# A change to a kernel

A Trainium2 kernel in raw Bass. Each change is traced through the code before it is run; then its result is given, and at the end why.

## The inputs

From the reference program:

~~~python
kernel_name = 'mk_decoder_preln_d2_seqx_r4_38a69a'
~~~

The reference program's inputs, by name, type and shape:

~~~text
x: float32 [8, 256, 256]
ctx_768: float32 [8, 256, 192]
L0_attn_Wq: float32 [4, 256, 256]
L0_attn_bq: float32 [4, 256]
L0_attn_Wk: float32 [4, 256, 256]
L0_attn_bk: float32 [4, 256]
L0_attn_Wv: float32 [4, 256, 256]
L0_attn_bv: float32 [4, 256]
L0_attn_Wo: float32 [4, 256, 256]
L0_attn_bo: float32 [4, 256]
L0_attn_W1: float32 [4, 256, 1024]
L0_attn_b1: float32 [4, 1024]
L0_attn_W2: float32 [4, 1024, 256]
L0_attn_b2: float32 [4, 256]
L0_attn_g1: float32 [4, 256]
L0_attn_be1: float32 [4, 256]
L0_attn_g2: float32 [4, 256]
L0_attn_be2: float32 [4, 256]
L0_attn_gf: float32 [256]
L0_attn_bef: float32 [256]
L0_xattn_Wv: float32 [128, 256]
L0_xattn_bv: float32 [128]
L0_xattn_Wt: float32 [128, 192]
L0_xattn_bt: float32 [128]
L0_ffn_gate_w: float32 [256, 8]
L0_ffn_w0: float32 [256, 256]
L0_ffn_b0: float32 [256]
L0_ffn_w1: float32 [256, 256]
L0_ffn_b1: float32 [256]
L1_attn_in_proj_w: float32 [1024, 256]
L1_attn_in_proj_b: float32 [1024]
L1_attn_conv_w: float32 [512, 1, 4]
L1_attn_conv_b: float32 [512]
L1_attn_x_proj_w: float32 [96, 512]
L1_attn_dt_proj_w: float32 [512, 64]
L1_attn_dt_proj_b: float32 [512]
L1_attn_out_proj_w: float32 [256, 512]
L1_attn_out_proj_b: float32 [256]
L1_attn_A_log: float32 [512, 16]
L1_attn_D: float32 [512]
L1_xattn_Wq: float32 [256, 512]
L1_xattn_Wk: float32 [192, 512]
L1_xattn_Wv: float32 [192, 512]
L1_xattn_Wo: float32 [512, 256]
L1_xattn_bo: float32 [256]
L1_ffn_Wr: float32 [256, 8]
L1_ffn_br: float32 [8]
L1_ffn_W1: float32 [8, 256, 1024]
L1_ffn_b1: float32 [8, 1024]
L1_ffn_W2: float32 [8, 1024, 256]
L1_ffn_b2: float32 [8, 256]
~~~

## The kernel

This version passes the check below. Parts that the changes do not touch are left out, as marked.

~~~python
import numpy as np
import concourse.bass as bass
from concourse import mybir
from contextlib import ExitStack
F32 = mybir.dt.float32
BF16 = mybir.dt.bfloat16
I32 = mybir.dt.int32
I16 = mybir.dt.int16
ALU = mybir.AluOpType
ACT = mybir.ActivationFunctionType
AX = mybir.AxisListType.X
P = 128
B, S, D = 8, 256, 256
N = B * S
NT = N // P
KC = D // P
PAIRS = B // 2
TT = 4
W = TT * P
L, H, HD, FF = 4, 16, 16, 1024
FM = FF // P
# ... lines 22 to 26 left out
IC = DI // P
NG = 2
UNITS = NS // NG * IC
QH, QD = 8, 64
QI = QH * QD
QC = QI // P
NE, EF, CAP = 8, 1024, N * 2 // 8
# ... lines 34 to 38 left out
SCALE = QD ** -0.5
# ... lines 40 to 46 stand in the diff
VALUE_COPIES = (0, 1, 6, 8)
LAST_SLOTS = (9, 12, 15, 18, 21, 24, 27, 30)
HEAD = "AAAAAAVVAAVVVVVAA"
HEAD_A, HEAD_V = HEAD.count("A"), HEAD.count("V")
LATE, LATE_X = 10, 2
# ... lines 52 to 56 left out
C_ALL = C_LOWER + NE * NE
# ... lines 58 to 73 left out
class Steps:
    def __init__(self, eng, sem):
        self.eng, self.sem, self.base, self.n = eng, sem, 0, 0
    def loop(self, it, per):
        self.enter()
        self.per = per
        self.at(it * per)
    def enter(self):
        self.start = self.base + self.n
    def at(self, done):
        self.base, self.n = self.start + done, 0
    def end_loop(self, times):
        assert self.n == self.per, (self.n, self.per)
        self.base, self.n = self.start + times * self.per, 0
    def mark(self, ins):
        self.n += 1
        ins.then_inc(self.sem, 1)
        return self.base + self.n
    def passed(self, count):
        self.eng.wait_ge(self.sem, count)
    def after(self, ins):
        self.passed(self.mark(ins))
    def apart(self, ins):
        self.n += 1
        ins.then_inc(self.sem, 1)
        hold(self.eng, self.sem, self.base + self.n)
def hold(eng, sem, value):
    eng.wait_ge(sem, value)
    eng.sem_inc(HELD[0], 1)
# ... lines 103 to 126 left out
        self.lone, self.score, self.tr, self.rows, self.out, self.av = lone, score, tr, out[0], out[1], av
class Arena:
    def __init__(self, tile, at):
        self.tile, self.at, self.top = tile, at, at
# ... lines 131 to 139 left out
def decoder(nc, t, out):
    ctx = ExitStack()
    def sem(name):
        return ctx.enter_context(nc.semaphore(name))
    ts = bass.ts
# ... lines 145 to 147 left out
    xst = keep(NT, D)
    hst = keep(NT, D)
    const = keep(C_ALL)
    stats, mv, ve, rstd = keep(TT, 6), keep(TT, 2), keep(TT), keep(TT)
# ... lines 152 to 158 left out
    wq, wk, wv, wo = a(KC, D), a(KC, D), a(KC, D), a(KC, D)
    qf, kf, kE, kO = a(KC, W), a(KC, W), a(KC, W), a(KC, W)
    hT = a(KC, W)
    vecs = a(7, D)
    w1, w2 = a(KC, FF), a(FM, D)
    qkb, qkb1 = a(2 * KC), a(2 * KC)
    b1 = a(FM)
# ... lines 166 to 170 left out
    reach, rden = expq[:, 0:KC, :], expq[:, KC:2 * KC, :]
# ... lines 172 to 188 left out
    r_gf, r_bef, r_out, r_xo = (rows2[:, i * D:(i + 1) * D] for i in range(4))
# ... lines 190 to 203 left out
        first = 0 if p is None else PAIRS - 2
# ... lines 205 to 209 left out
    zs, xs, dt, dtx = a(IC, W), a(IC, W), a(IC, W), a(IC, W)
    dtr_bc, more = a(W), a(W)
# ... lines 212 to 214 left out
    late = a.at
    Bs, Cs = zip(*((a(NG, W), a(NG, W)) for _ in range(2)))
    units_at = a.at
    dA, uh = [a(NG, W) for _ in range(2)], [a(NG, W) for _ in range(2)]
    dA.append(a(NG, W))
    uh.append(uh_2)
# ... lines 221 to 229 stand in the diff
    ctxN = a(W)
    a_top = a.at
    assert layers_top <= ctxN_at
    a = Arena(const, C_BD)
# ... lines 234 to 238 left out
    cnt, sel, top = a(NT, NE), a(NT, NE), [a(NT, NE) for _ in range(2)]
    picked, before, rank = a(NT, NE), a(NT, NE), a(NT, NE)
    lt, rk, base, over = ([a(NT) for _ in range(2)] for _ in range(4))
    tags = [a(NT, 2) for _ in range(2)]
# ... lines 243 to 248 stand in the diff
    b1e, b2e = [a(EF // P) for _ in range(2)], [a(D) for _ in range(2)]
    xg, xgT, gTe, ye = [a(TT, D) for _ in range(2)], a(KC, W), a(EF // P, W), [a(TT, D) for _ in range(2)]
    assert a.at <= ARENA, a.at
    rows_to = nc.dram_tensor("rows_to_experts", (NE * CAP, D), F32, kind="Internal").ap()
    bc_rows = nc.dram_tensor("bc_rows", (BC, W), F32, kind="Internal").ap()
    tags_to = nc.dram_tensor("tags_to_experts", (NE * CAP, 2), F32, kind="Internal").ap()
    pa = [ctx.enter_context(nc.psum_tensor(f"pa{i}", [P, 512], F32)) for i in range(4)]
    pt = [ctx.enter_context(nc.psum_tensor(f"pt{i}", [P, 512], F32)) for i in range(2)]
    po = [ctx.enter_context(nc.psum_tensor(f"po{i}", [P, 512], F32)) for i in range(2)]
# ... lines 258 to 260 left out
    def cross_banks(p, n):
        if p is None and n is None:
            return CrossBanks(True, lone_score, lone_tr, (lone_out, lone_out), (bank_av, pa[1]))
        return CrossBanks(False, (bank_score, bank_score), (bank_tr, bank_tr), (bank_tr, bank_score), (bank_av, bank_av))
# ... lines 265 to 274 stand in the diff
    ytr_done, ytr_out = sem("ytr_done"), sem("ytr_out")
# ... lines 276 to 279 left out
    reach_ready, den_done, den_out = sem("reach_ready"), sem("den_done"), sem("den_out")
    wo_done, r1_ready, y_ready, yb_ready = sem("wo_done"), sem("r1_ready"), sem("y_ready"), sem("yb_ready")
    up_done, gelu_ready, down_done, down_out = sem("up_done"), sem("gelu_ready"), sem("down_done"), sem("down_out")
    zero_ready, zeroed = sem("zero_ready"), sem("zeroed")
# ... lines 284 to 290 stand in the diff
    v2_done, v2_out = sem("v2_done"), sem("v2_out")
    proj_added = sem("proj_added")
    in_done, in_out, conv_ready, xs_ready, xp_done, xp_out = (
        sem(n) for n in ("in_done", "in_out", "conv_ready", "xs_ready", "xp_done", "xp_out"))
# ... lines 295 to 297 left out
        sem(n) for n in ("da_ready", "scan_done", "hc_ready", "ysum_done", "yg_ready", "proj_done"))
    s2_done, nm_ready, pexp_ready = (sem(n) for n in ("s2_done", "nm_ready", "pexp_ready"))
    pT_done, pT_out, av2_done, at2_ready, wo2_done = (sem(n) for n in ("pT_done", "pT_out", "av2_done", "at2_ready", "wo2_done"))
    route_done, wo2_out = sem("route_done"), sem("wo2_out")
# ... lines 302 to 313 stand in the diff
    LAST = L * PAIRS
# ... lines 315 to 317 left out
    W2_IN, CROSS_W_IN = 16 * 13, 16 * 6
    GROUPS = PAIRS + 4 * L * PAIRS + PAIRS
    def row(i, n):
        return vecs[:, i, :].unsqueeze(1).broadcast_to([P, n, D])
    def two(tile, s):
        return tile[:, 2 * s:2 * s + 2, :]
# ... lines 324 to 337 stand in the diff
            after(kf_ready, KC)
            sp.dma_start(qkb, t["qk_bias"][l]).then_inc(qkv_w_in, 16)
            after(vaug_ready, 2)
            after(xb_ready, 1)
            sp.dma_start(vecs[:, V_BV:V_G1, :], t["rows"][l, V_BV:V_G1].partition_broadcast(P)).then_inc(bvo_in, 16)
            after(wo_done, 2)
            sp.dma_start(wo, t["L0_attn_Wo"][l].rearrange("(k p) n -> p k n", p=P)).then_inc(wo_in, 16)
            after(y_ready, 2)
            sp.dma_start(vecs[:, V_G1:V_B2, :], t["rows"][l, V_G1:V_B2].partition_broadcast(P)).then_inc(ln1_in, 16)
            after(gelu_ready, FM)
            sp.dma_start(w1, t["L0_attn_W1"][l].rearrange("(k p) n -> p k n", p=P)).then_inc(w1_in, 16)
# ... lines 349 to 358 stand in the diff
        sp.dma_start(tags_to, t["tags"]).then_inc(tags_set, 16)
        for dst, name in ((w_sv, "sim_wv"), (w_gate, "gate"), (w_pair, "pair_w"), (w_in, "ssm_in"), (w_xp, "ssm_xp"),
                          (w_out, "ssm_out"), (w_r, "L1_ffn_Wr")):
            sp.dma_start(dst, t[name].rearrange("(k p) n -> p k n", p=P)).then_inc(w_in_2, 16)
        sp.dma_start(w_st[:, 0, :], t["sim_wt"][0:P, :]).then_inc(w_in_2, 16)
        sp.dma_start(w_st[DTR:P, 1, :], t["sim_wt"][P:CT, :]).then_inc(w_in_2, 16)
        for dst, name in ((w_dt, "ssm_dt"), (cols, "cols"), (acol, "a_log")):
# ... lines 366 to 372 stand in the diff
        context(0, ctxN, ctxN_more, ctxn_in)
        sp.wait_ge(h_ready, LAYERS_DONE)
        for dst, name in ((w_q, "L1_xattn_Wq"), (w_o, "L1_xattn_Wo")):
            sp.dma_start(dst, t[name].rearrange("(k p) n -> p k n", p=P)).then_inc(w_cross_in, 16)
        for dst, name in ((w_k, "L1_xattn_Wk"), (w_v, "L1_xattn_Wv")):
# ... lines 378 to 402 left out
        def expert_weights(e, j):
            sp.dma_start(w1e[j], t["L1_ffn_W1"][e].rearrange("(k p) n -> p k n", p=P)).then_inc(we_in[j], 16)
            sp.dma_start(b1e[j], t["b1e_cols"][e]).then_inc(we_in[j], 16)
            sp.dma_start(w2e[j], t["L1_ffn_W2"][e].rearrange("(m p) n -> p m n", p=P)).then_inc(we_in[j], 16)
            sp.dma_start(b2e[j], t["L1_ffn_b2"][e].partition_broadcast(P)).then_inc(we_in[j], 16)
        def expert_rows(e, j):
# ... lines 409 to 415 stand in the diff
            expert_weights(j, j)
        sp.dma_start(out[N:N + CAP, :].rearrange("(t p) d -> p t d", p=P), xst[:, 0:TT, :]).then_inc(out_done, 16)
# ... lines 418 to 432 left out
    def _(pool):
        step = Steps(pool, pool_step)
        def deviations(n, c, k):
            hold(pool, var_ready, n)
            step.apart(nc.gpsimd.tensor_scalar(ve[:, c:c + k], mv[:, c:c + k, 1], LN_EPS, None, ALU.add))
# ... lines 438 to 452 stand in the diff
                la, p = attn
            if after is not None:
                hold(pool, h_ready, 2 * n + 4)
                hold(pool, ht_done, 2 * n + 2)
                nc.gpsimd.tensor_copy(hbuf, hst[:, ts(after, TT), :]).then_inc(hbuf_ready, 1)
            if ffn:
                groups = 4 * m if end is None else 4 * m + end
# ... lines 460 to 463 left out
            if ffn:
# ... lines 465 to 467 left out
                for s in range(2):
                    hold(pool, y_ready, 2 * m + s + 1)
                    nc.gpsimd.tensor_tensor(two(yb, s), two(y, s), row(V_B2, 2), ALU.add).then_inc(yb_ready, 1)
            if attn:
                hold(pool, bvo_in, 16 * la + 16)
# ... lines 473 to 478 stand in the diff
                    deviations(PAIRS + groups + 3, 0, TT)
                    more = 1
# ... lines 481 to 503 left out
        def send_rows(first, end, places):
# ... lines 505 to 507 left out
            for i in range(first, end):
                if places == 1:
                    pool.wait_ge(av2_done, 16 * (PAIRS - 1) + i + 5)
                for k in range(2):
# ... lines 512 to 530 stand in the diff
                if p is None:
                    pool.sem_inc(xf_kept, 1)
                else:
                    nc.gpsimd.tensor_copy(hst[:, ts(q, TT), :], xr).then_inc(xf_kept, 1)
# ... lines 535 to 542 left out
        for i in range(NT):
            for k in range(2):
                nc.gpsimd.indirect_dma_start(
# ... lines 546 to 552 stand in the diff
            pool.wait_ge(slot_rows_ready, e + 1)
            for i in range(TT):
                pool.wait_ge(ye_ready[j], TT * (e // 2) + i + 1)
# ... lines 556 to 563 stand in the diff
            m = n - 1
            def input_evacuated(n, k):
                act.wait_ge(ht_done, 2 * n + k + 1)
                nc.scalar.copy(hT[:, k, :], po[k][:, :]).then_inc(ht_out, 1)
# ... lines 568 to 593 left out
            def scores_copied(s):
                block = 3 * s + 1
                if block >= SLOTS // 4:
                    act.wait_ge(av_done, BLOCKS * n + block - SLOTS // 4 + 1)
# ... lines 598 to 608 stand in the diff
        attention_and_ffn(act, layer)
        a_ = nc.scalar.activation
# ... lines 611 to 634 left out
        step = Steps(act, act_step)
# ... lines 636 to 641 left out
        def mixer(p, q, n, head_alone=False):
# ... lines 643 to 689 left out
            def x_half(c):
                act.wait_ge(in_done, 8 * n + c + 1)
                a_(xpad[:, c, :, 3:3 + S], x_banks[c][:, :].rearrange("p (s t) -> p s t", s=2), ACT.Identity,
                   bias=in_b[:, c:c + 1]).then_inc(in_out, 1)
            def z_half(c):
                act.wait_ge(in_done, 8 * n + IC + c + 1)
                a_(zs[:, c, :], z_banks[c][:, :], ACT.Silu, bias=in_b[:, IC + c:IC + c + 1]).then_inc(in_out, 1)
# ... lines 697 to 708 stand in the diff
                g, c = i // IC, i % IC
# ... lines 710 to 738 left out
            def cross(i):
                if i % 2 == 0 and 1 <= i // 2 <= 16:
                    u = i // 2 - 1
                    tile, h0 = u // 4, 4 * (u % 4 // 2) + u % 2
                    act.wait_ge(nm_ready, 16 * q + u + 1)
# ... lines 744 to 750 stand in the diff
                    value_out(VALUE_COPIES.index(i))
# ... lines 752 to 821 left out
            routed = LATE_X if q is not None and n is not None else 0
# ... lines 823 to 829 left out
            if p is not None:
                for k in range(4) if n is not None else ():
                    late(routed + k, kT[:, k, :], late_banks[k])
                for s in range(2):
                    late(routed + 4 + s, xnT[:, :, s * S:(s + 1) * S], late_banks[s])
            if n is not None:
                step.at(ACT_STEPS * n)
# ... lines 837 to 889 stand in the diff
                last = v.bn_stats(out=stats[:, i, :], in_=hst[:, pair * TT + i, :])
            step.apart(last)
# ... lines 892 to 894 left out
        def end_added(pair, group):
            dve.wait_ge(rstd_ready, group)
            rows, old = hst[:, ts(pair, TT), :], xst[:, ts(pair, TT), :]
# ... lines 898 to 903 left out
        def layer(n, attn, ffn, end, after, head=None):
# ... lines 905 to 941 left out
            if attn:
# ... lines 943 to 965 left out
                for s in range(2):
                    dve.wait_ge(v_done, 2 * n + s + 1)
                    for i in range(2):
                        last = v.tensor_tensor(vpad[:, 2 * s + i, :].rearrange("p (h e) -> p h e", h=H)[:, :, 0:HD],
# ... lines 970 to 978 stand in the diff
                    dve.wait_ge(av_done, BLOCKS * n + block - SLOTS // 4 + 1)
                for g in range(4):
                    dve.wait_ge(sc_done, 4 * (BLOCKS * n + block) + g + 1)
                    v.tensor_tensor(scm[:, (4 * block + g) % SLOTS, :, :], pa[g][:, :].rearrange("p (h q) -> p h q", h=4),
                                    tri.unsqueeze(1).broadcast_to([P, 4, P]), ALU.mult).then_inc(scm_ready, 1)
            def divide(s):
                dve.wait_ge(av_done, BLOCKS * n + 3 * s + 3)
                v.tensor_tensor(attT[:, :, s * S:(s + 1) * S], pt[s][:, :].rearrange("p (k t) -> p k t", k=KC),
                                rden[:, :, s * S:(s + 1) * S], ALU.mult).then_inc(att_ready, 1)
# ... lines 988 to 996 left out
            if head is not None:
# ... lines 998 to 1011 left out
                assert step.n == FFN_STEPS + END_STEPS + HEAD_ALONE, step.n
# ... lines 1013 to 1018 stand in the diff
                end_added(end, PAIRS + 4 * m + ended + 3)
            if ffn:
# ... lines 1021 to 1113 left out
        def mixer(p, q, n, head_alone=False):
# ... lines 1115 to 1126 left out
            def wide(r, n):
                return r.unsqueeze(1).broadcast_to([P, n, r.shape[1]])
            def rows_of(pair):
                return [xst[:, bass.ds(pair * TT + i, 1), :].rearrange("p a d -> p (a d)") for i in range(TT)]
# ... lines 1131 to 1145 left out
            def inverse(count, norm):
                dve.wait_ge(head_a, HEAD_A * n + count)
                step.after(v.tensor_scalar(norm, norm, NORM_MIN, None, ALU.max))
                step.after(v.reciprocal(norm, norm))
# ... lines 1150 to 1179 left out
            def head(i):
# ... lines 1181 to 1216 left out
                if i == 22:
                    scaled(head_groups[2], rows_of(n), xnt).then_inc(xn_ready, 1)
            if head_alone:
                return head
            def cross(i):
# ... lines 1222 to 1229 stand in the diff
                    step.after(v.reciprocal(sm[:, tile, :], sm[:, tile, :]))
                    v.tensor_tensor(at2.rearrange("p (h d) -> p h d", h=QH), at.av[tile % 2][:, :].rearrange("p (h d) -> p h d", h=QH),
                                    sm[:, tile, :].unsqueeze(2).broadcast_to([P, QH, QD]), ALU.mult).then_inc(at2_ready, 1)
                if i % 8 == 3 + drain and i >= 11 + drain:
# ... lines 1234 to 1241 stand in the diff
                if c == 0:
# ... lines 1243 to 1261 left out
            def convolved(c):
                dve.wait_ge(in_out, 8 * n + c + 1)
                dst = xs[:, c, :].rearrange("p (s t) -> p s t", s=2)
                for tap in range(KCONV):
                    at = KCONV - 1 - tap
                    src, w_tap = xpad[:, c, :, at:at + S], cw[:, c, at:at + 1]
# ... lines 1268 to 1274 left out
            def step_sizes():
                halves = [slice(0, IC // 2), slice(IC // 2, IC)]
# ... lines 1277 to 1288 stand in the diff
                    v.tensor_tensor(dt[:, half], dt[:, half], soft_l[:, half], ALU.add).then_inc(dt_ready, 1)
                    dve.wait_ge(dt_ready, 2 * n + k + 1)
                    v.tensor_tensor(dtx[:, half], dt[:, half], xs[:, half], ALU.mult).then_inc(dtx_ready, 1)
# ... lines 1292 to 1310 left out
            if n is not None:
# ... lines 1312 to 1314 left out
                if first:
# ... lines 1316 to 1334 stand in the diff
                scaled(tail_group + 1, rows, xnt).then_inc(xn_ready, 1)
            if q is not None:
                statistics(rows_of(q))
# ... lines 1338 to 1360 left out
        chosen(NT - TT, NT)
# ... lines 1362 to 1369 stand in the diff
                def evicted(s):
                    dve.wait_ge(down3_done[j], 2 * q + s + 1)
                    v.tensor_tensor(two(ye[j], s), po[s][:, :].rearrange("p (t d) -> p t d", t=2),
                                    b2e[j].unsqueeze(1).broadcast_to([P, 2, D]), ALU.add).then_inc(down3_out[j], 1)
                def rows_of_slots():
                    dve.wait_ge(tags_in[j], 16 * q + 16)
                    v.tensor_scalar(slot_rows[j], slot_tags[j][:, :, 0], 0.0, None, ALU.add).then_inc(slot_rows_ready, 1)
                def gated(s):
                    dve.wait_ge(down3_out[j], 2 * q + s + 1)
                    for i in (2 * s, 2 * s + 1):
                        v.tensor_scalar(ye[j][:, i, :], ye[j][:, i, :], slot_tags[j][:, i, 1:2], None, ALU.mult).then_inc(ye_ready[j], 1)
                if first and j == 0:
                    evicted(0)
                    evicted(1)
                    rows_of_slots()
                    gated(0)
                    gated(1)
                else:
                    rows_of_slots()
                    for s in range(2):
# ... lines 1390 to 1397 stand in the diff
        def transposed(dst, src):
            return nc.tensor.transpose(dst, src, ident)
        pe.wait_ge(const_in, 16)
        def layer(n, attn, ffn, end, after):
            m = n - 1
            def scores(block):
                s, part = block // 3, block % 3
                keys_of, rows_of = 2 * s + part // 2, 2 * s + (part + 1) // 2
# ... lines 1406 to 1610 left out
        def kept_busy(bank, count):
            for _ in range(count):
                mm(bank[:, :], ident, last_kT[:, 0, :], start=True, stop=True)
        def mixer(p, q, n, head_alone=False):
# ... lines 1615 to 1710 left out
            def scores2(u, banks=at.score, keys=last_kT if at.lone else kT):
                tile, j, e = u // 4, u % 4 // 2, u % 2
                if u > ahead:
# ... lines 1714 to 1719 stand in the diff
                last.then_inc(s2_done, 1)
# ... lines 1721 to 1933 left out
            if p is not None:
                for m in range(4):
                    if n is None and m == 3:
                        pe.wait_ge(late_out, late_base + LATE - 2)
                        scores2(0, lone_score, last_kT)
# ... lines 1939 to 1944 stand in the diff
# ... lines 1945 to 1947 left out
            if p is not None:
                pe.wait_ge(late_out, late_base + LATE + (LATE_X if q is not None else 0))
# ... lines 1950 to 1985 stand in the diff
    c = np.ascontiguousarray
    rows = [f["L0_attn_" + n] for n in ("bv", "bo", "g1", "be1", "b2", "g2", "be2")]
# ... lines 1988 to 2030 left out
~~~

## The check

Each version is built for the chip and then run in the instruction-level simulator with its race detector on. The run must end, and the outputs must be finite and agree with the reference within bounds. A version can fail by a data race, a semaphore race, a deadlock, NaN or inf, wrong values, a read of memory that it has not written, or a refusal by the build. The simulator fills memory that was never written with NaN and refuses most reads of bytes that still belong to an earlier tile.

## Change 1, to the kernel above

~~~diff
--- before.py
+++ after.py
@@ -40,7 +40,7 @@
 ATTN_STEPS, FFN_STEPS = 4, 12
 BLOCKS, SLOTS = 6, 12
 END_STEPS, HEAD_ALONE = 5, 28
-HEAD_STEPS, TAIL_STEPS, CROSS_STEPS = 47, 5, 22
+HEAD_STEPS, TAIL_STEPS, CROSS_STEPS = 45, 5, 5
 ACT_STEPS = 2 * UNITS
 CROSS_SLOTS = 38
 ROUTED_EARLY = 36
@@ -221,9 +221,9 @@
     def chunks_at(at):
         return arena[:, at:at + IC * W].rearrange("p (c t) -> p c t", c=IC)
     xpad = arena[:, units_at:units_at + IC * 2 * (S + KCONV - 1)].rearrange("p (c s t) -> p c s t", c=IC, s=2)
-    soft_e, soft_l, soft_d, soft_r = chunks_at(units_at), chunks_at(units_at + IC * W), dtx, chunks_at(late + 2 * NG * W)
+    soft_e, soft_l, soft_d = chunks_at(units_at), chunks_at(units_at + IC * W), dtx
     qT, kT, vv = a(QC, W), a(QC, W), a(TT, QI)
-    mx, nm, sm = a(4, 2), a(4, 2), a(TT, QH)
+    nm, sm = a(4, 2), a(TT, QH)
     pexp, pT = [a(2, S) for _ in range(2)], [a(4, P) for _ in range(2)]
     at2, at2T = a(QI), a(QC, P)
     ctxN_at = a.at
@@ -243,6 +243,7 @@
     gate = [one[:, :, 1] for one in tags]
     gexp = a(NT)
     into = [a(NT).bitcast(I32) for _ in range(2)]
+    last_base = a(TT, D)
     slot_tags, slot_rows = [a(TT, 2) for _ in range(2)], [a(TT).bitcast(I32) for _ in range(2)]
     weights_at = a.at
     w1e, w2e = [a(KC, EF) for _ in range(2)], [a(EF // P, D) for _ in range(2)]
@@ -265,10 +266,12 @@
     value_banks, route_banks, route_bank = (po[1], po[1], po[0], po[0]), (pa[2], pa[3]), pa[2]
     lone_score, lone_tr, lone_out = (pt[1], pt[0]), (po[0], pa[3]), pa[2]
     dt_banks, late_banks = (pa[3], pa[0], pa[1], pa[2]), (po[0], po[1], pt[0], pt[1])
+    last_banks = (po[0], po[1], pa[0], pa[1])
     const_in, x_in = sem("const_in"), [sem(f"x_in{p}") for p in range(PAIRS)]
     qkv_w_in, wo_in, w1_in, w2_in = sem("qkv_w_in"), sem("wo_in"), sem("w1_in"), sem("w2_in")
     bvo_in, ln1_in, ln2_in = sem("bvo_in"), sem("ln1_in"), sem("ln2_in")
     dve_step, pool_step, act_step = sem("dve_step"), sem("pool_step"), sem("act_step")
+    first_step = sem("first_step")
     var_ready, rstd_ready = sem("var_ready"), sem("rstd_ready")
     h_ready, hbuf_ready, xb_ready = sem("h_ready"), sem("hbuf_ready"), sem("xb_ready")
     ht_done, ht_out = sem("ht_done"), sem("ht_out")
@@ -284,7 +287,7 @@
     out_done = sem("out_done")
     w_cross_in = sem("w_cross_in")
     w_in_2, ctx_in, a_exp, a_ready = sem("w_in_2"), sem("ctx_in"), sem("a_exp"), sem("a_ready")
-    xn_ready, xc_ready, xf_kept = sem("xn_ready"), sem("xc_ready"), sem("xf_kept")
+    xn_ready, xf_kept = sem("xn_ready"), sem("xf_kept")
     ctxn_in, head_done, head_a, head_v = sem("ctxn_in"), sem("head_done"), sem("head_a"), sem("head_v")
     ge_ready, sil_ready = sem("ge_ready"), sem("sil_ready")
     late_done, late_out, tail_tr = sem("late_done"), sem("late_out"), sem("tail_tr")
@@ -302,12 +305,14 @@
     u_ready, dtx_ready = sem("u_ready"), sem("dtx_ready")
     at2T_done, at2T_out = sem("at2T_done"), sem("at2T_out")
     xr_ready = sem("xr_ready")
+    r_out_added, r_xo_added = sem("r_out_added"), sem("r_xo_added")
     soft_e_ready, soft_u_ready, abs_ready, relu_ready = sem("soft_e_ready"), sem("soft_u_ready"), sem("abs_ready"), sem("relu_ready")
     logits_ready, sel_ready, rank_done, lt_ready, gexp_ready, places_ready = (
         sem(n) for n in ("logits_ready", "sel_ready", "rank_done", "lt_ready", "gexp_ready", "places_ready"))
     scattered, tr3_done, tr3_out, up3_done, gelu3_ready = (sem(n) for n in ("scattered", "tr3_done", "tr3_out", "up3_done", "gelu3_ready"))
     we_in, xg_in, down3_done, ye_ready, ye_added = ([sem(f"{n}{j}") for j in range(2)] for n in ("we_in", "xg_in", "down3_done", "ye_ready", "ye_added"))
     down3_out, tags_in = ([sem(f"{n}{j}") for j in range(2)] for n in ("down3_out", "tags_in"))
+    last_base_in, last_base_ready, last_down_done = sem("last_base_in"), sem("last_base_ready"), sem("last_down_done")
     tokens_in, tags_set, tags_ready, tags_sent, slot_rows_ready = sem("tokens_in"), sem("tags_set"), sem("tags_ready"), sem("tags_sent"), sem("slot_rows_ready")
     HELD[0] = sem("held")
     V_BV, V_BO, V_G1, V_BE1, V_B2, V_G2, V_BE2 = range(7)
@@ -324,14 +329,31 @@
     block = ctx.enter_context(nc.Block())
     @block.sync
     def _(sp):
-        sp.dma_start(const, t["consts"]).then_inc(const_in, 16)
-        for p in range(PAIRS):
+        def rows_in_pair(p):
             sp.dma_start(xst[:, TT * p:TT * p + TT, :],
                          t["x"][p * W:(p + 1) * W, :].rearrange("(t p) d -> p t d", p=P)).then_inc(x_in[p], 16)
-        def layer_weights(l, first):
+        def square(tile, name, l, done):
+            sp.dma_start(tile, t[name][l].rearrange("(k p) n -> p k n", p=P)).then_inc(done, 16)
+        def first_weights():
+            rows_in_pair(0)
+            sp.dma_start(const, t["consts"]).then_inc(const_in, 16)
+            square(wq, "L0_attn_Wq", 0, qkv_w_in)
+            sp.dma_start(qkb, t["qk_bias"][0]).then_inc(qkv_w_in, 16)
+            square(wk, "L0_attn_Wk", 0, qkv_w_in)
+            square(wv, "L0_attn_Wv", 0, qkv_w_in)
+            rows_in_pair(1)
+            sp.dma_start(vecs[:, V_BV:V_G1, :], t["rows"][0, V_BV:V_G1].partition_broadcast(P)).then_inc(bvo_in, 16)
+            rows_in_pair(2)
+            rows_in_pair(3)
+            square(wo, "L0_attn_Wo", 0, wo_in)
+            square(w1, "L0_attn_W1", 0, w1_in)
+            sp.dma_start(b1, t["b1_cols"][0]).then_inc(w1_in, 16)
+            sp.dma_start(vecs[:, V_G1:V_B2, :], t["rows"][0, V_G1:V_B2].partition_broadcast(P)).then_inc(ln1_in, 16)
+            sp.dma_start(w2, t["L0_attn_W2"][0].rearrange("(m p) n -> p m n", p=P)).then_inc(w2_in, 16)
+            sp.dma_start(vecs[:, V_B2:, :], t["rows"][0, V_B2:].partition_broadcast(P)).then_inc(ln2_in, 16)
+        def layer_weights(l):
             def after(sem, per_pair):
-                if not first:
-                    sp.wait_ge(sem, l * PAIRS * per_pair)
+                sp.wait_ge(sem, l * PAIRS * per_pair)
             after(v_done, 2)
             for tile, name in ((wq, "L0_attn_Wq"), (wk, "L0_attn_Wk"), (wv, "L0_attn_Wv")):
                 sp.dma_start(tile, t[name][l].rearrange("(k p) n -> p k n", p=P)).then_inc(qkv_w_in, 16)
@@ -349,10 +371,9 @@
             sp.dma_start(b1, t["b1_cols"][l]).then_inc(w1_in, 16)
             after(down_done, 2)
             sp.dma_start(w2, t["L0_attn_W2"][l].rearrange("(m p) n -> p m n", p=P)).then_inc(w2_in, 16)
-            if not first:
-                sp.wait_ge(h_ready, 2 * PAIRS + 2 * l * PAIRS)
+            sp.wait_ge(h_ready, 2 * PAIRS + 2 * l * PAIRS)
             sp.dma_start(vecs[:, V_B2:, :], t["rows"][l, V_B2:].partition_broadcast(P)).then_inc(ln2_in, 16)
-        layer_weights(0, True)
+        first_weights()
         sp.wait_ge(zero_ready, 1)
         for q in range(4):
             sp.dma_start(rows_to.rearrange("(q p r) d -> q p (r d)", q=4, p=P)[q], zero).then_inc(zeroed, 16)
@@ -366,7 +387,7 @@
             sp.dma_start(dst, t[name]).then_inc(w_in_2, 16)
         sp.dma_start(rows2, t["rows2"].partition_broadcast(P)).then_inc(w_in_2, 16)
         with sp.Fori(1, L) as l:
-            layer_weights(l, False)
+            layer_weights(l)
         def context(p, first, more, done):
             sp.dma_start(first, t["ctxT"][0:P, ts(p, W)]).then_inc(done, 16)
             sp.dma_start(more, t["ctxT"][P:CT, ts(p, W)]).then_inc(done, 16)
@@ -409,7 +430,7 @@
             sp.dma_start(xg[j], rows_to[ts(e, CAP), :].rearrange("(t p) d -> p t d", p=P)).then_inc(xg_in[j], 16)
         def slot_tags_in(e, j):
             sp.dma_start(slot_tags[j], tags_to[ts(e, CAP), :].rearrange("(t p) c -> p t c", p=P)).then_inc(tags_in[j], 16)
-        sp.wait_ge(xc_ready, PAIRS)
+        sp.wait_ge(proj_added, 2 * PAIRS)
         for one in tags:
             sp.dma_start(one, t["tokens"]).then_inc(tokens_in, 16)
         for j in range(2):
@@ -438,15 +459,10 @@
             nc.gpsimd.tensor_tensor(rstd[:, c:c + k], ve[:, c:c + k], mhalf[:, 0:k], ALU.pow).then_inc(rstd_ready, 1)
         nc.gpsimd.memset(zero, 0.0).then_inc(zero_ready, 1)
         hold(pool, const_in, 16)
-        step.enter()
         deviations(1, 0, TT)
         pool.wait_ge(h_ready, 2)
         nc.gpsimd.tensor_copy(hbuf, hst[:, 0:TT, :]).then_inc(hbuf_ready, 1)
-        with pool.Fori(1, PAIRS) as p:
-            step.at(p)
-            deviations(p + 1, 0, TT)
-        step.at(PAIRS)
-        step.enter()
+        deviations(2, 0, TT)
         def layer(n, attn, ffn, end, after):
             m = n - 1
             if attn:
@@ -473,6 +489,10 @@
                 if ffn:
                     hold(pool, r1_ready, 2 * m + 2)
                 nc.gpsimd.tensor_tensor(xb, hst[:, ts(p, TT), :], row(V_BO, TT), ALU.add).then_inc(xb_ready, 1)
+            if not ffn:
+                for p in range(2, PAIRS):
+                    deviations(p + 1, 0, TT)
+                step.enter()
             if ffn:
                 more = 0
                 if end is not None:
@@ -512,19 +532,30 @@
                     nc.gpsimd.indirect_dma_start(
                         out=rows_to, out_offset=bass.IndirectOffsetOnAxis(ap=into[k][:, i:i + 1], axis=0), in_=hst[:, i, :], in_offset=None,
                         bounds_check=NE * CAP - 1, oob_is_err=False).then_inc(scattered, 16)
+        def bias_added(pair, row, done):
+            nc.gpsimd.dma_start(out=xst[:, ts(pair, TT), :], in_=row.unsqueeze(1).broadcast_to([P, TT, D]), accum_op=ALU.add).then_inc(done, 16)
         def mixer(p, q, n):
             heads, tails, ends = begun(p, q)
             groups = 3 * heads + tails + ends
             step.at(groups + 1)
+            if n is not None and p is None:
+                hold(pool, xn_ready, 3)
+                hold(pool, w_in_2, W2_IN)
+                bias_added(n, r_out, r_out_added)
             if p is None and n is None:
                 send_rows(0, NT - TT, 1)
             if n is not None and p is not None:
                 for k in range(3):
                     deviations(GROUPS + groups + k + 1, 0, TT)
+                hold(pool, xn_ready, groups + 3)
+                bias_added(n, r_out, r_out_added)
             more = 3 if n is not None else 0
             if p is not None:
                 deviations(GROUPS + groups + more + 1, 0, TT)
                 more += 1
+                if n is not None:
+                    hold(pool, xn_ready, 3 * heads + tails + 4)
+                    bias_added(p, r_xo, r_xo_added)
             if q is not None:
                 deviations(GROUPS + groups + more + 1, 0, TT)
                 hold(pool, xr_ready, q + 1)
@@ -546,7 +577,7 @@
                     out=tags_to, out_offset=bass.IndirectOffsetOnAxis(ap=into[k][:, i:i + 1], axis=0), in_=tags[k][:, i, :], in_offset=None,
                     bounds_check=NE * CAP - 1, oob_is_err=False).then_inc(tags_sent, 16)
         pool.wait_ge(out_done, 16 * (PAIRS + 1))
-        for e in range(NE):
+        for e in range(NE - 1):
             j = e % 2
             if e:
                 pool.wait_ge(ye_added[1 - j], 16 * TT * ((e + 1) // 2))
@@ -556,8 +587,20 @@
                 nc.gpsimd.indirect_dma_start(
                     out=out, out_offset=bass.IndirectOffsetOnAxis(ap=slot_rows[j][:, i:i + 1], axis=0), in_=ye[j][:, i, :], in_offset=None,
                     bounds_check=N + CAP - 1, oob_is_err=True, compute_op=ALU.add).then_inc(ye_added[j], 16)
-        for j in range(2):
-            pool.wait_ge(ye_added[j], 16 * TT * (NE // 2))
+        pool.wait_ge(ye_added[0], 16 * TT * (NE // 2))
+        pool.wait_ge(slot_rows_ready, NE)
+        for i in range(TT):
+            nc.gpsimd.indirect_dma_start(
+                out=last_base[:, i, :], out_offset=None, in_=out,
+                in_offset=bass.IndirectOffsetOnAxis(ap=slot_rows[1][:, i:i + 1], axis=0),
+                bounds_check=N + CAP - 1, oob_is_err=False).then_inc(last_base_in, 16)
+        pool.wait_ge(last_base_in, 16 * TT)
+        for i in range(TT):
+            pool.wait_ge(ye_ready[1], TT * (NE // 2 - 1) + i + 1)
+            nc.gpsimd.indirect_dma_start(
+                out=out, out_offset=bass.IndirectOffsetOnAxis(ap=slot_rows[1][:, i:i + 1], axis=0), in_=ye[1][:, i, :], in_offset=None,
+                bounds_check=N + CAP - 1, oob_is_err=False).then_inc(ye_added[1], 16)
+        pool.wait_ge(ye_added[1], 16 * TT * (NE // 2))
     @block.scalar
     def _(act):
         def layer(n, attn, ffn, end, after):
@@ -598,11 +641,11 @@
                 for g in range(4):
                     act.wait_ge(sc_done, 4 * (BLOCKS * n + block) + g + 1)
                     nc.scalar.copy(scm[:, (4 * block + g) % SLOTS, :, :], pa[g][:, :].rearrange("p (h q) -> p h q", h=4)).then_inc(sco_ready, 1)
-            if not ffn:
-                act.wait_ge(zeroed, 16 * 4)
             if attn:
                 scores_copied(0)
                 scores_copied(1)
+                if not ffn:
+                    act.wait_ge(zeroed, 16 * 4)
                 if after is not None:
                     for k in range(KC):
                         input_evacuated(n + 1, k)
@@ -697,12 +740,15 @@
             def conv_silu(c):
                 act.wait_ge(conv_ready, IC * n + c + 1)
                 a_(xs[:, c, :], xs[:, c, :], ACT.Silu).then_inc(xs_ready, 1)
-            def late(k, dst, bank):
+            def late(k, dst, bank, scale=None):
                 act.wait_ge(late_done, LATE * tails + LATE_X * ends + k + 1)
                 bank = bank[:, :]
                 if len(dst.shape) == 3:
                     bank = bank.rearrange("p (k t) -> p k t", k=KC)
-                nc.scalar.copy(dst, bank).then_inc(late_out, 1)
+                if scale is None:
+                    nc.scalar.copy(dst, bank).then_inc(late_out, 1)
+                else:
+                    a_(dst, bank, ACT.Copy, scale=scale).then_inc(late_out, 1)
             def past_start(tile):
                 return tile.rearrange("p n (s t) -> p (n s) t", s=2)[:, :, 1:]
             def decay_exp(i, p):
@@ -744,7 +790,7 @@
                     if u >= 2:
                         act.wait_ge(pT_done, 16 * q + u - 1)
                     for b in range(2):
-                        last = a_(pexp[u % 2][:, b, :], at.score[u % 2][:, b * S:(b + 1) * S], ACT.Exp, bias=nm[:, u % 4, b:b + 1], scale=SCALE,
+                        last = a_(pexp[u % 2][:, b, :], at.score[u % 2][:, b * S:(b + 1) * S], ACT.Exp, bias=nm[:, u % 4, b:b + 1], scale=-1.0,
                                   accum_out=sm[:, tile, h0 + 2 * b:h0 + 2 * b + 1])
                     last.then_inc(pexp_ready, 1)
                 if i in VALUE_COPIES and not at.lone:
@@ -837,53 +883,56 @@
                 decay_value(0, decay_steps(0, decay_exp(0, n), n))
             if p is not None:
                 for k in range(4):
-                    late(routed + 6 + k, qT[:, k, :], late_banks[(6 + k) % 4])
+                    late(routed + 6 + k, qT[:, k, :], late_banks[(6 + k) % 4], -SCALE)
             if n is None:
                 for s in range(2):
                     late((LATE if p is not None else 0) + s, xrT[:, :, s * S:(s + 1) * S], route_banks[s])
         last_layer_and_first_head(mixer(None, None, 0, True))
         ssm_and_cross(act, mixer)
         top_gates(NT - TT, NT, 2)
-        with act.Fori(0, NE // 2) as q:
-            for j in range(2):
-                for s in range(2):
-                    act.wait_ge(tr3_done, 4 * q + 2 * j + s + 1)
-                    nc.scalar.copy(xgT[:, :, s * S:(s + 1) * S], pt[s][:, :].rearrange("p (k t) -> p k t", k=KC)).then_inc(tr3_out, 1)
-                act.wait_ge(we_in[j], 64 * q + 64)
-                for m in range(EF // P):
-                    act.wait_ge(up3_done, 16 * q + 8 * j + m + 1)
-                    a_(gTe[:, m, :], pa[m % 4][:, :], ACT.Gelu, bias=b1e[j][:, m:m + 1]).then_inc(gelu3_ready, 1)
+        def expert_rows_out(q, j):
+            for s in range(2):
+                act.wait_ge(tr3_done, 4 * q + 2 * j + s + 1)
+                nc.scalar.copy(xgT[:, :, s * S:(s + 1) * S], pt[s][:, :].rearrange("p (k t) -> p k t", k=KC)).then_inc(tr3_out, 1)
+        def expert_gelus(q, j):
+            act.wait_ge(we_in[j], 64 * q + 64)
+            for m in range(EF // P):
+                act.wait_ge(up3_done, 16 * q + 8 * j + m + 1)
+                a_(gTe[:, m, :], pa[m % 4][:, :], ACT.Gelu, bias=b1e[j][:, m:m + 1]).then_inc(gelu3_ready, 1)
+        expert_rows_out(0, 0)
+        with act.Fori(0, NE // 2 - 1) as q:
+            expert_gelus(q, 0)
+            expert_rows_out(q, 1)
+            expert_gelus(q, 1)
+            expert_rows_out(q + 1, 0)
+        expert_gelus(NE // 2 - 1, 0)
+        expert_rows_out(NE // 2 - 1, 1)
+        expert_gelus(NE // 2 - 1, 1)
     @block.vector
     def _(dve):
         step = Steps(dve, dve_step)
         v = nc.vector
-        def normalise(n, c, src, dst):
-            for i, one in enumerate(src):
-                last = v.bn_stats(out=stats[:, c + i, :], in_=one)
-            step.apart(last)
-            for i in range(len(src)):
-                last = v.bn_aggr(out=mv[:, c + i, :], in_=stats[:, c + i, :])
+        first = Steps(dve, first_step)
+        def first_statistics(p):
+            dve.wait_ge(x_in[p], 16)
+            for i in range(TT):
+                last = v.bn_stats(out=stats[:, i, :], in_=xst[:, p * TT + i, :])
+            first.apart(last)
+            for i in range(TT):
+                last = v.bn_aggr(out=mv[:, i, :], in_=stats[:, i, :])
             last.then_inc(var_ready, 1)
-            dve.wait_ge(rstd_ready, n)
-            for i, one in enumerate(src):
-                last = v.tensor_scalar(dst[i], one, mv[:, c + i, 0:1], rstd[:, c + i:c + i + 1], ALU.subtract, ALU.mult)
-            return last
+        def first_normalised(p):
+            dve.wait_ge(rstd_ready, p + 1)
+            for i in range(TT):
+                last = v.tensor_scalar(hst[:, p * TT + i, :], xst[:, p * TT + i, :], mv[:, i, 0:1], rstd[:, i:i + 1], ALU.subtract, ALU.mult)
+            last.then_inc(h_ready, 2)
+        first_statistics(0)
         step.after(v.memset(vpad, 0.0))
+        step.enter()
         dve.wait_ge(const_in, 16)
-        step.enter()
-        def first_rows(p):
-            step.at(p)
-            at = [bass.ds(p * TT + i, 1) for i in range(TT)]
-            normalise(p + 1, 0, [xst[:, j, :].rearrange("p a d -> p (a d)") for j in at],
-                      [hst[:, j, :].rearrange("p a d -> p (a d)") for j in at]).then_inc(h_ready, 2)
-        dve.wait_ge(x_in[0], 16)
-        first_rows(0)
-        for p in range(1, PAIRS):
-            dve.wait_ge(x_in[p], 16)
-        with dve.Fori(1, PAIRS) as p:
-            first_rows(p)
-        step.at(PAIRS)
-        step.enter()
+        first_normalised(0)
+        first_statistics(1)
+        first_normalised(1)
         def end_statistics(pair):
             dve.wait_ge(w_in_2, W2_IN)
             for i in range(TT):
@@ -970,9 +1019,12 @@
                                                po[s][:, ts(i, D)].rearrange("p (h e) -> p h e", h=H),
                                                vecs[:, V_BV, :].rearrange("p (h e) -> p h e", h=H), ALU.add)
                     last.then_inc(vaug_ready, 1)
+            def inverse(c):
+                dve.wait_ge(den_out, 2 * n + c + 1)
+                step.after(v.reciprocal(rden[:, c, :], rden[:, c, :]))
+            if attn and ffn:
                 for c in range(KC):
-                    dve.wait_ge(den_out, 2 * n + c + 1)
-                    step.after(v.reciprocal(rden[:, c, :], rden[:, c, :]))
+                    inverse(c)
             def mask_scores(tile):
                 block = 3 * (tile // 2) + 2 * (tile % 2)
                 if block >= SLOTS // 4:
@@ -1013,6 +1065,21 @@
                 return
             if end is not None:
                 end_statistics(end)
+            if attn and not ffn:
+                mask_scores(0)
+                inverse(0)
+                first_statistics(2)
+                mask_scores(1)
+                first_normalised(2)
+                inverse(1)
+                mask_scores(2)
+                first_statistics(3)
+                divide(0)
+                first_normalised(3)
+                mask_scores(3)
+                divide(1)
+                assert step.n == ATTN_STEPS
+                return
             if attn:
                 mask_scores(0)
             if end is not None:
@@ -1222,8 +1289,7 @@
                 if i % 2 == 0 and i // 2 < 16:
                     u = i // 2
                     dve.wait_ge(s2_done, 16 * q + u + 1)
-                    step.after(v.tensor_reduce(mx[:, u % 4, :], at.score[u % 2][:, :].rearrange("p (b j) -> p b j", b=2), AX, ALU.max))
-                    v.tensor_scalar(nm[:, u % 4, :], mx[:, u % 4, :], -SCALE, None, ALU.mult).then_inc(nm_ready, 1)
+                    v.tensor_reduce(nm[:, u % 4, :], at.score[u % 2][:, :].rearrange("p (b j) -> p b j", b=2), AX, ALU.min).then_inc(nm_ready, 1)
                 if i % 8 == 0 and i >= 8:
                     tile = i // 8 - 1
                     dve.wait_ge(av2_done, 16 * q + 4 * tile + 4)
@@ -1234,8 +1300,8 @@
                     tile = (i - 11 - drain) // 8
                     row_of = xst[:, bass.ds(q * TT + tile, 1), :].rearrange("p a d -> p (a d)")
                     dve.wait_ge(wo2_done, 4 * q + tile + 1)
-                    if tile == 0:
-                        dve.wait_ge(xc_ready, q + 1)
+                    if tile == 0 and not at.lone:
+                        dve.wait_ge(r_xo_added, 16 * q + 16)
                     v.tensor_tensor(row_of, at.out[:, 0:D], row_of, ALU.add).then_inc(wo2_out, 1)
             def drive(i):
                 g, c = i // IC, i % IC
@@ -1277,12 +1343,10 @@
                 for k, half in enumerate(halves):
                     dve.wait_ge(soft_e_ready, 2 * n + k + 1)
                     v.tensor_scalar(soft_d[:, half], soft_e[:, half], 1.0, None, ALU.add).then_inc(soft_u_ready, 1)
-                step.after(v.tensor_scalar(soft_r, soft_e, 0.5, -1.0, ALU.mult, ALU.add))
                 dve.wait_ge(soft_u_ready, 2 * n + 2)
                 step.after(v.scalar_tensor_tensor(soft_e, soft_d, 1.0, soft_e, ALU.subtract, ALU.subtract))
-                step.after(v.tensor_tensor(soft_e, soft_e, soft_r, ALU.mult))
                 dve.wait_ge(relu_ready, IC * n + IC)
-                step.after(v.tensor_tensor(dt, dt, soft_e, ALU.add))
+                step.after(v.tensor_tensor(dt, dt, soft_e, ALU.subtract))
                 for k, half in enumerate(halves):
                     dve.wait_ge(soft_ready, 2 * n + k + 1)
                     step.after(v.scalar_tensor_tensor(soft_l[:, half], soft_d[:, half], 1.0, soft_l[:, half], ALU.is_gt, ALU.mult))
@@ -1316,19 +1380,18 @@
                     end_statistics(PAIRS - 1)
                     end_added(PAIRS - 1, GROUPS + 3)
             if p is not None:
-                rows, pair = rows_of(p), xst[:, ts(p, TT), :]
+                rows = rows_of(p)
                 for s in range(2):
                     half = xst[:, bass.ds(p * TT + 2 * s, 2), :]
                     dve.wait_ge(proj_done, 2 * p + s + 1)
+                    if s == 0:
+                        dve.wait_ge(r_out_added, 16 * p + 16)
                     v.tensor_tensor(half, (proj_banks if n is not None else last_proj_banks)[s][:, :].rearrange("p (t d) -> p t d", t=2), half, ALU.add).then_inc(proj_added, 1)
-                dve.wait_ge(proj_added, 2 * p + 2)
-                v.tensor_tensor(pair, pair, wide(r_out, TT), ALU.add).then_inc(xc_ready, 1)
-                hold(dve, xc_ready, p + 1)
+                hold(dve, proj_added, 2 * p + 2)
                 statistics(rows)
             if q is not None:
                 cross(UNITS + 3 + drain)
                 dve.wait_ge(wo2_out, 4 * q + 4)
-                step.apart(v.tensor_tensor(xst[:, ts(q, TT), :], xst[:, ts(q, TT), :], wide(r_xo, TT), ALU.add))
             if p is not None:
                 if q is not None:
                     dve.wait_ge(tail_tr, p)
@@ -1362,8 +1425,23 @@
         ranked(NT - TT, NT, 2)
         placed(NT - TT, NT)
         weighed(NT - TT, NT, 2)
-        def experts_out(q, first):
-            for j in range(2):
+        def last_expert_out():
+            q = NE // 2 - 1
+            dve.wait_ge(we_in[1], 64 * q + 64)
+            dve.wait_ge(ye_added[1], 16 * TT * q)
+            dve.wait_ge(tags_in[1], 16 * q + 16)
+            v.tensor_scalar(slot_rows[1], slot_tags[1][:, :, 0], 0.0, None, ALU.add).then_inc(slot_rows_ready, 1)
+            dve.wait_ge(last_base_in, 16 * TT)
+            for i in range(TT):
+                v.scalar_tensor_tensor(last_base[:, i, :], b2e[1], slot_tags[1][:, i, 1:2], last_base[:, i, :], ALU.mult, ALU.add)\
+                    .then_inc(last_base_ready, 1)
+            for i in range(TT):
+                dve.wait_ge(last_base_ready, i + 1)
+                dve.wait_ge(last_down_done, i + 1)
+                v.scalar_tensor_tensor(ye[1][:, i, :], last_banks[i][:, 0:D], slot_tags[1][:, i, 1:2], last_base[:, i, :], ALU.mult, ALU.add)\
+                    .then_inc(ye_ready[1], 1)
+        def experts_out(q, first, count=2):
+            for j in range(count):
                 dve.wait_ge(we_in[j], 64 * q + 64)
                 if not first:
                     dve.wait_ge(ye_added[j], 16 * TT * q)
@@ -1390,8 +1468,10 @@
                         evicted(s)
                         gated(s)
         experts_out(0, True)
-        with dve.Fori(1, NE // 2) as q:
+        with dve.Fori(1, NE // 2 - 1) as q:
             experts_out(q, False)
+        experts_out(NE // 2 - 1, False, 1)
+        last_expert_out()
     @block.tensor
     def _(pe):
         mm = nc.tensor.matmul
@@ -1714,6 +1794,8 @@
                     pe.wait_ge(pexp_ready, 16 * q + u - ahead)
                 if not at.lone and u >= 6 and u % 4 == 2:
                     pe.wait_ge(wo2_out, 4 * q + u // 4)
+                if at.lone:
+                    kept_busy(banks[u % 2], 1)
                 for b in range(2):
                     last = mm(banks[u % 2][:, b * S:(b + 1) * S], qT[ts(e, QD), 2 * j + b, ts(tile, P)],
                               keys[ts(e, QD), 2 * j + b, (tile // 2) * S:(tile // 2 + 1) * S], start=True, stop=True)
@@ -1939,6 +2021,8 @@
                     queries(m)
             if n is None:
                 rows_routed()
+                if p is not None:
+                    kept_busy(pa[1], 1)
                 router(late_base + (LATE if p is not None else 0) + LATE_X)
             if p is not None:
                 if q is not None and n is not None:
@@ -1950,36 +2034,56 @@
         last_layer_and_first_head(mixer(None, None, 0, True))
         ssm_and_cross(pe, mixer)
         ranks(NT - TT, NT, 2)
-        def experts(q, first):
-            for j in range(2):
-                pe.wait_ge(xg_in[j], 16 * q + 16)
-                for s in range(2):
-                    if j:
-                        pe.wait_ge(tr3_out, 4 * q + s + 1)
-                    for c in range(KC):
-                        for i in range(2):
-                            last = transposed(pt[s][:, ts(2 * c + i, P)], xg[j][:, 2 * s + i, ts(c, P)])
-                    last.then_inc(tr3_done, 1)
-                pe.wait_ge(we_in[j], 64 * q + 64)
-                pe.wait_ge(tr3_out, 4 * q + 2 * j + 2)
+        def expert_transposed(q, j):
+            pe.wait_ge(xg_in[j], 16 * q + 16)
+            for s in range(2):
+                for c in range(KC):
+                    for i in range(2):
+                        last = transposed(pt[s][:, ts(2 * c + i, P)], xg[j][:, 2 * s + i, ts(c, P)])
+                last.then_inc(tr3_done, 1)
+        def expert_up(q, j):
+            pe.wait_ge(we_in[j], 64 * q + 64)
+            pe.wait_ge(tr3_out, 4 * q + 2 * j + 2)
+            for m in range(EF // P):
+                if m >= 4:
+                    pe.wait_ge(gelu3_ready, 16 * q + 8 * j + m - 3)
+                for c in range(KC):
+                    last = mm(pa[m % 4][:, :], w1e[j][:, c, ts(m, P)], xgT[:, c, :], start=c == 0, stop=c == KC - 1)
+                last.then_inc(up3_done, 1)
+        def expert_down(q, j, first=False):
+            if not first:
+                pe.wait_ge(down3_out[1 - j], 2 * q + 2 * j)
+            for s in range(2):
+                for i in range(2):
+                    for m in range(EF // P):
+                        if s == 0 and i == 0:
+                            pe.wait_ge(gelu3_ready, 16 * q + 8 * j + m + 1)
+                        last = mm(po[s][:, ts(i, D)], gTe[:, m, ts(2 * s + i, P)], w2e[j][:, m, :], start=m == 0, stop=m == EF // P - 1)
+                last.then_inc(down3_done[j], 1)
+        def last_down():
+            q = NE // 2 - 1
+            pe.wait_ge(down3_out[0], NE)
+            for i in range(TT):
                 for m in range(EF // P):
-                    if m >= 4:
-                        pe.wait_ge(gelu3_ready, 16 * q + 8 * j + m - 3)
-                    for c in range(KC):
-                        last = mm(pa[m % 4][:, :], w1e[j][:, c, ts(m, P)], xgT[:, c, :], start=c == 0, stop=c == KC - 1)
-                    last.then_inc(up3_done, 1)
-                if j or not first:
-                    pe.wait_ge(down3_out[1 - j], 2 * q + 2 * j)
-                for s in range(2):
-                    for i in range(2):
-                        for m in range(EF // P):
-                            if s == 0 and i == 0:
-                                pe.wait_ge(gelu3_ready, 16 * q + 8 * j + m + 1)
-                            last = mm(po[s][:, ts(i, D)], gTe[:, m, ts(2 * s + i, P)], w2e[j][:, m, :], start=m == 0, stop=m == EF // P - 1)
-                    last.then_inc(down3_done[j], 1)
-        experts(0, True)
-        with pe.Fori(1, NE // 2) as q:
-            experts(q, False)
+                    if i == 0:
+                        pe.wait_ge(gelu3_ready, 16 * q + 8 + m + 1)
+                    last = mm(last_banks[i][:, 0:D], gTe[:, m, ts(i, P)], w2e[1][:, m, :], start=m == 0, stop=m == EF // P - 1)
+                last.then_inc(last_down_done, 1)
+        def experts(q, first=False, more=True):
+            expert_up(q, 0)
+            expert_transposed(q, 1)
+            expert_down(q, 0, first)
+            expert_up(q, 1)
+            if more:
+                expert_transposed(q + 1, 0)
+                expert_down(q, 1)
+            else:
+                last_down()
+        expert_transposed(0, 0)
+        experts(0, first=True)
+        with pe.Fori(1, NE // 2 - 1) as q:
+            experts(q)
+        experts(NE // 2 - 1, more=False)
     ctx.close()
 def host_arrays(inputs):
     f = {k: np.asarray(a) for k, a in inputs.items()}
~~~

### Trace

1. The diff, hunk by hunk.
 - Constants: HEAD_STEPS 47→45, CROSS_STEPS 22→5.
 - Tiles: `soft_r` and `mx` go, `last_base` (TT, D) comes. New `last_banks` = po[0], po[1], pa[0], pa[1].
 - Semaphores: `xc_ready` goes. `first_step`, `r_out_added`, `r_xo_added` and three `last_*` come.
 - Sync: first weights reordered, `proj_added` replaces `xc_ready`.
 - Pool: pairs 2 and 3 normalised inside the first layer. `bias_added` is an accumulating DMA into `xst`. The last expert gathers, then stores plainly.
 - Scalar: `zeroed` wait moved, qT scaled by -SCALE, exp with scale -1.0, expert loop peeled.
 - Vector: first rows unrolled, min replaces max, softplus correction shortened, bias adds removed, last expert fused.
 - Tensor: `kept_busy` fillers, expert stages reordered, `last_down`.

2. Step counts. The softplus block loses two `step.after` calls, so 47-2 = 45. Cross loses 16 `tensor_reduce` steps and one `step.apart` for `r_xo`, so 22-17 = 5, the four reciprocals plus one `statistics`. Both constants agree.

3. Softplus. With e and u = 1+e in fp32, the old correction was ((u-1)-e)(0.5e-1). The new one is -((u-1)-e). The term is a rounding residue, so dropping the factor moves dt only at rounding level. The wait `soft_u_ready, 2 * n + 2` still precedes the overwrite of `soft_e`.

4. Scores. qT now carries -SCALE, so the bank holds -SCALE·s. Its minimum is -max(SCALE·s), written to `nm`. Exp takes -1.0·bank + nm, which is SCALE·s - max. The sign is right. `nm` is written directly with `nm_ready` on the same instruction, so the lost `mx` needs no wait.

5. First rows. `first_statistics(0)`, `first_normalised(0)`, then `first_statistics(1)` reuse `stats` and `mv`. Pool's second `deviations(2, 0, TT)` waits `var_ready` 2, incremented by a `bn_aggr` queued after the pair-0 normalise. The VectorE queue is strict FIFO and the next op starts after the pipe empties, so `rstd` is not overwritten under a reader. Pairs 2 and 3 take counts 3 and 4. Layer-0 `qkv_w_in` still gets 64 from four DMAs, and `w1_in` two.

6. Last expert. Pool waits `ye_added[0]` at 16·4·4 = 256. At e = 6 it had waited `ye_added[1]` at 16·4·3 = 192, so all seven earlier experts have landed before the gather. The stores follow `last_base_in` 64, so none overlaps a gather. The result is down·gate + (b2·gate + base), as before. Bank pa[0] is last read by the gelu of m = 4 and pa[1] by m = 5. `last_down` waits for all eight gelus before leaving its first group, so those banks are free when i = 2. po[0] and po[1] are guarded by `down3_out[0], NE` = 8, four experts of two evictions each.

7. Expert reorder on PE. `expert_transposed(q, 1)` drops its own `tr3_out` wait, but the preceding `expert_up(q, 0)` waits `tr3_out` 4q+2, which covers both pt banks. Scalar overwrites xgT only after `tr3_done`, and MATMULs complete in program order, so the up matmuls have finished reading. This closes.

8. The bias DMAs need counts. Pool in a steady mixer does `hold(pool, xn_ready, groups + 3)`, then `bias_added(n, r_out, r_out_added)`, and only afterwards the tail's `deviations(GROUPS + groups + more + 1, 0, TT)`. Here `groups = 3 * heads + tails + ends`. What feeds `xn_ready`? The printed increments are the head's scaled groups and the tail's `scaled(tail_group + 1, rows, xnt).then_inc(xn_ready, 1)`. The end group is paired in Pool with `hold(pool, xr_ready, q + 1)`, so its output announces itself on `xr_ready`. The end's own vector lines are left out.

9. Counting trips, with three per head and one per tail. The body of `begun` is left out; the numbering implies heads = p+1, tails = p, ends = q. At n = 0 the hold is 3, met by head 0. At n = 1, p = 0: groups = 3, hold 6, met by heads 0 and 1. At n = 2, p = 1, q = 0: groups = 6+1+0 = 7, hold 10, and `xn_ready` after head 2 is 9+1 = 10. At n = 3, p = 2, q = 1: groups = 9+2+1 = 12, hold 15, but after head 3 the value is 12+2 = 14.

10. Can something else supply the fifteenth? It is tail 2's scaled. That instruction needs its `rstd` group, produced by Pool's tail `deviations`, queued after the hold. Pool waits for DVE and DVE waits for Pool. The second new hold, `3 * heads + tails + 4`, also equals 9+2+4 = 15 there, and is meant for the moment after the tail. That the same change leaves `ends` out of it confirms that ends do not count on `xn_ready`. If ends did count, this second hold would fall one short at n = 3 and let the accumulate write `xst` under the tail's reads, so the two holds cannot both be right.

11. The remaining bias path. The removed `step.apart` added `r_xo` to every q. The new add runs only under `if n is not None`, that is p = 0, 1, 2. Pair 3, whose cross is lone and skips the `r_xo_added` wait, gets none in any printed line. If that row is non-zero, its values would be wrong, but this comes after the stall.

12. Weighing. The layers, softplus, score sign and experts close on quoted waits. The stall at n = 3 does not depend on timing: 14 is the most that `xn_ready` can reach while Pool stands at 15. The missing `r_xo` for pair 3 comes later and would matter only in a run that ended. The hidden end lines and `begun` are the remaining doubt. The forecast is a deadlock in the mixer with n = 3.

Verdict before the run: it deadlocks (chance of passing: 6 in 100).

### Result

The version failed with a semaphore race.

~~~text
SemaphoreRace: DVE (I-6239) waits for semaphore $205 r_out_added >= 16, which can be met by Pool (I-876) (incremented it to 16) and also by Pool (I-902) (incremented it to 32): on hardware the wait may pass after either.
~~~

## Trying a fix

DVE waits in the tail with p = 0 for `r_out_added` 16, meaning pair 0's bias. Pool I-876 is most likely `bias_added(0, ...)` and I-902 `bias_added(1, ...)`. The mixer with p = 0, n = 1 issues the second before that tail, held only by `xn_ready`. Its 16 engine increments are ordered neither after DVE's wait nor after the first DMA's increments. The new `bias_added` calls on one semaphore set this off. Pool must wait for `16 * n` before reissuing; this keeps one semaphore. `r_xo_added` needs no such wait, since the tail's `xn_ready` follows DVE's wait. Steps 9 and 11 name two further slips: `groups + 3` likely counts ends, and pair 3 lost its `r_xo` add. Both are mended.

~~~diff
--- before.py
+++ after.py
@@ -548,5 +548,6 @@
                 for k in range(3):
                     deviations(GROUPS + groups + k + 1, 0, TT)
-                hold(pool, xn_ready, groups + 3)
+                hold(pool, xn_ready, 3 * heads + tails + 3)
+                pool.wait_ge(r_out_added, 16 * n)
                 bias_added(n, r_out, r_out_added)
             more = 3 if n is not None else 0
@@ -554,7 +555,6 @@
                 deviations(GROUPS + groups + more + 1, 0, TT)
                 more += 1
-                if n is not None:
-                    hold(pool, xn_ready, 3 * heads + tails + 4)
-                    bias_added(p, r_xo, r_xo_added)
+                hold(pool, xn_ready, 3 * heads + tails + more)
+                bias_added(p, r_xo, r_xo_added)
             if q is not None:
                 deviations(GROUPS + groups + more + 1, 0, TT)
@@ -1301,5 +1301,5 @@
                     row_of = xst[:, bass.ds(q * TT + tile, 1), :].rearrange("p a d -> p (a d)")
                     dve.wait_ge(wo2_done, 4 * q + tile + 1)
-                    if tile == 0 and not at.lone:
+                    if tile == 0:
                         dve.wait_ge(r_xo_added, 16 * q + 16)
                     v.tensor_tensor(row_of, at.out[:, 0:D], row_of, ALU.add).then_inc(wo2_out, 1)
~~~

Each `r_out` DMA now starts after the earlier ones have fully counted, so 16 can come only from the first. At n = 3 the hold becomes 14, which heads and tails supply. With `more` equal to 4 or 1, the `r_xo` hold fits mixers with and without a head, and the lone cross finds 64. The main risks are the left-out `begun` and the left-out `xn_ready` increments, on which these counts rest, and a further fault that the first one hid. Chance of passing: 77 in 100.

The patched version passed the check.

The run confirms that the patched version passes, though not on a chip. The wait for `16 * n` cures the race and gives up only the overlap of one `r_out` DMA with the next. The message's counts of 16 and 32 on `r_out_added` fit the first and the second `r_out` DMA, while the new counts on `xn_ready` rest on left-out lines, `begun` among them. No run tested the `3 * heads + tails + 3` hunk or the pair 3 hunk alone, so the runs prove neither of these two faults.

## Why change 1 failed

The rule is in the message and in the Trainium skill's DMA page: 16 engines each add 1, so two DMAs on one semaphore can fill a count before the earlier one has landed. Before the change VectorE added `r_out` itself, after its own wait on `proj_added`, and no DMA took part.

A chip could be harmed: VectorE could read and write `xst` rows while the accumulate is still reading and rewriting them, losing a bias or a projection.

The trace in hindsight. No step traced `r_out_added`. Steps 8 to 10 counted only what releases the holds on `xn_ready` and never asked what separates one `bias_added` from the next. At n = 1 step 9 itself gave "hold 6, met by heads 0 and 1". That shows no dependence on the first DMA or on `dve.wait_ge(r_out_added, 16 * p + 16)`, so the race was visible there.

The message does not show the stall at n = 3 (15 against 14). It is likely real, but it rests on left-out lines, and the patched version drops `ends` from that hold together with the other edits, so its run does not settle it. Step 12 was wrong to rank it first, because the race concerns pairs 0 and 1.

Step 11's missing `r_xo` add for pair 3 is real in the printed lines. Whether the check would notice it is not shown, since the patched version restores the add and the failing run ended on the race.

Step 5 said the next VectorE op starts only after the pipe empties; the skill's VectorE page says an op that is not held starts earlier.

To carry over. When compute work is moved to repeated DMAs that increment one semaphore, and a consumer waits for the count of one of them and not for the total, check for each issue that the previous increment of 16 has landed, or that the consumer has passed its wait, and not only that the new DMA's inputs are ready.
